# A change to a kernel

A Trainium2 kernel in Tile for eight cores. Each change is traced through the code before it is run; then its result is given, and at the end why.

## The inputs

From the reference program:

~~~python
kernel_name = 'mk_xattn_ffn_d1_seqx_r4_c7e211'
~~~

The reference program's inputs, by name, type and shape, before any split over the cores:

~~~text
x: bfloat16 [4, 512, 1024]
ctx_4096: bfloat16 [4, 64, 1024]
L0_xattn_Wq: bfloat16 [1536, 1024]
L0_xattn_Wk: bfloat16 [384, 1024]
L0_xattn_Wv: bfloat16 [384, 1024]
L0_xattn_Wo: bfloat16 [1024, 1536]
L0_ffn_w_gate: bfloat16 [2752, 1024]
L0_ffn_w_up: bfloat16 [2752, 1024]
L0_ffn_w_down: bfloat16 [1024, 2752]
~~~

## The kernel

This version passes the check below.

~~~python
from contextlib import ExitStack
from concourse import mybir, bass
from concourse.masks import make_identity
from concourse.libnrt import PhysicalAddress, get_dma_mask_from_physical, logical_to_physical_core_id
BF = mybir.dt.bfloat16
F32 = mybir.dt.float32
I8 = mybir.dt.int8
ALU = mybir.AluOpType
AF = mybir.ActivationFunctionType
X = mybir.AxisListType.X
POOL = mybir.EngineType.Pool
SCALE = 96.0 ** -0.5
GROUPS = [list(range(8))]
def input_shard_spec():
    eight = ("core_a", "core_b", "hbm")
    return {
        "x": (("core_a", "core_b"), None, None),
        "ctx_4096": (("core_a", "core_b"), None, None),
        "L0_xattn_Wq": ("hbm", None),
        "L0_xattn_Wk": ("hbm", None),
        "L0_xattn_Wv": ("hbm", None),
        "L0_xattn_Wo": (eight, None),
        "L0_ffn_w_gate": (eight, None),
        "L0_ffn_w_up": (eight, None),
        "L0_ffn_w_down": (eight, None),
    }
def kernel(tc, ins, outs):
    nc = tc.nc
    out = outs[0]
    x, ctx = ins["x"], ins["ctx_4096"]
    Wq, Wk, Wv, Wo = (ins["L0_xattn_" + n] for n in ("Wq", "Wk", "Wv", "Wo"))
    Wg, Wu, Wd = (ins["L0_ffn_w_" + n] for n in ("gate", "up", "down"))
    V, S, G, T = nc.vector, nc.scalar, nc.gpsimd, nc.tensor
    es = ExitStack()
    P0 = es.enter_context(tc.sbuf_pool(name="p0", bufs=1))
    idt = P0.tile([128, 128], BF, name="idt")
    make_identity(nc, idt[:])
    half = P0.tile([128, 1], F32, name="half")
    G.memset(half[:], -0.5)
    gu_all = [P0.tile([128, 8, 8, 344], BF, name="gu_all%d" % i) for i in range(2)]
    x1 = [P0.tile([128, 1024], F32, name="x1_%d" % c) for c in range(2)]
    xqT = [P0.tile([128, 8, 128], BF, name="xqT%d" % c) for c in range(2)]
    sx = [P0.tile([128, 1], F32, name="sx%d" % c) for c in range(2)]
    wsend = [P0.tile([128, 2752], BF, name="ws%d" % i) for i in range(2)]
    dsend = P0.tile([128, 22, 128], BF, name="dsend")
    def ln_stats(pool, src):
        st = pool.tile([128, 12], F32, name="bnst", bufs=3)
        mv = pool.tile([128, 4], F32, name="bnmv", bufs=4)
        V.bn_stats(st[:, 0:6], src[:, 0:512])
        V.bn_stats(st[:, 6:12], src[:, 512:1024])
        V.bn_aggr(mv[:, 0:2], st[:])
        V.tensor_scalar(mv[:, 2:3], mv[:, 1:2], 1e-5, None, ALU.add)
        G.tensor_tensor(mv[:, 3:4], mv[:, 2:3], half[:], ALU.pow)
        return mv
    def ln_norm(mv, src, dst):
        V.tensor_scalar(dst, src, mv[:, 0:1], mv[:, 3:4], ALU.subtract, ALU.mult)
    def absmax_scale(pool, am, s):
        n = s.shape[0]
        inv = pool.tile([128, 1], F32, name="inv", bufs=4)
        V.tensor_scalar(s, am, 1.0 / 127.0, 1e-8, ALU.mult, ALU.max)
        V.reciprocal(inv[0:n, :], s)
        return inv[0:n, :]
    def copy(eng, dst, src):
        if eng == "s":
            S.copy(dst, src)
        else:
            V.tensor_copy(dst, src)
    ae = ExitStack()
    A = ae.enter_context(tc.sbuf_pool(name="att", bufs=1))
    wo_all = A.tile([128, 8, 12, 128], BF, name="wo_all")
    aorecv = [A.tile([128, 1536], BF, name="aorecv%d" % c) for c in range(2)]
    wosend = A.tile([128, 12, 128], BF, name="wosend")
    qT = A.tile([128, 8, 512], BF, name="qT")
    kT = A.tile([128, 2, 576], BF, name="kT")
    v = A.tile([128, 4, 2, 98], BF, name="v")
    vc = A.tile([128, 2, 2, 98], BF, name="vc")
    xo = A.tile([128, 2, 1024], BF, name="xo")
    ee = ExitStack()
    e2 = ExitStack()
    E2 = e2.enter_context(tc.sbuf_pool(name="early2", bufs=1, side="right"))
    L1 = e2.enter_context(tc.sbuf_pool(name="loop", bufs=1, side="right"))
    E = ee.enter_context(tc.sbuf_pool(name="early", bufs=1, side="right"))
    aos = L1.tile([128, 3072], BF, name="aos")
    aosend = [aos[:, q * 768:(q + 1) * 768] for q in range(4)]
    ring = L1.tile([128, 18, 128], BF, name="ring")
    def blk(i, b, n=1):
        p = 2 + b if i % 2 == 0 else (11 + b if b < 7 else b - 7)
        return ring[:, p:p + n, :]
    pe1 = ExitStack()
    PE1 = pe1.enter_context(tc.psum_pool(name="ps1", bufs=1))
    pid = nc.sync.partition_id()
    G.memset(vc[:], 0.0)
    G.memset(vc[0:64, 0, :, 96:97], 1.0)
    G.memset(vc[64:128, 1, :, 96:97], 1.0)
    G.memset(v[:, :, :, 96:97], 1.0)
    G.memset(dsend[:, 21, :], 0.0)
    scratch = gu_all[1][:].rearrange("p r k o -> p (r k o)")
    def slot(i):
        return scratch[:, i * 1024:(i + 1) * 1024]
    def load(a, *parts):
        for (r0, n, w, src) in parts:
            nc.sync.dma_start(out=a[r0:r0 + n, 0:w], in_=src)
        return a
    def bank():
        return PE1.tile([128, 512], F32, name="bk", bufs=8)
    def transpose_blocks(mk, src, rows, dst, ncol=8, evict="s"):
        t = mk()[:].bitcast(BF).rearrange("p (k r) -> p k r", k=8)
        for k in range(ncol):
            T.transpose(t[:, k, 0:rows], src[0:rows, k * 128:(k + 1) * 128], idt[0:rows, 0:rows])
        copy(evict, dst, t[:, 0:ncol, 0:rows])
    xnT = E.tile([128, 8, 640], BF, name="xnT")
    wkT = aos[:, 0:1536].rearrange("p (k r) -> p k r", k=8)
    wvT = aos[:, 1536:3072].rearrange("p (k r) -> p k r", k=8)
    xt, wkv, wq = {}, {}, {}
    def load_x(t):
        xt[t] = load(slot(t), (0, 128, 1024, x[0, t * 128:(t + 1) * 128, :]))
    def load_kv(i, g):
        wkv[2 * i + g] = load(slot(5 + 2 * i + g), (0, 96, 1024, (Wk, Wv)[i][g * 96:(g + 1) * 96, :]))
    def load_q(i):
        g, j = i // 3, i % 3
        r0 = (4 * g + 3) * 96 + 32 * j
        wq[i] = load(slot(9 + i), (0, 96, 1024, Wq[(4 * g + j) * 96:(4 * g + j + 1) * 96, :]), (96, 32, 1024, Wq[r0:r0 + 32, :]))
    gu_nat = [[scratch[:, 16896 + t * 1024:17920 + t * 1024] for t in range(3)],
              [scratch[:, 19968:20992]] + [ring[:, 9 * t:9 * t + 8, :].rearrange("p b t -> p (b t)") for t in range(2)]]
    dn_nat = E2.tile([128, 2752], BF, name="dn")
    wo_nat = scratch[:, 15360:16896]
    def load_gu(wi, t):
        load(gu_nat[wi][t], (0, 128 if t < 2 else 88, 1024, (Wg, Wu)[wi][t * 128:min(344, t * 128 + 128), :]))
    load_x(0)
    load_kv(0, 0)
    load_x(1)
    load_kv(0, 1)
    load_x(2)
    load_q(0)
    load_x(3)
    cx = load(slot(4), (0, 64, 1024, ctx[0]), (64, 64, 1024, ctx[0]))
    load_q(1)
    load_kv(1, 0)
    load_kv(1, 1)
    load_gu(0, 0)
    load_gu(0, 1)
    load_gu(0, 2)
    load_q(2)
    load_gu(1, 0)
    load_q(3)
    load_gu(1, 1)
    load_gu(1, 2)
    load_q(4)
    load_q(5)
    load(dn_nat, (0, 128, 2752, Wd[:, :]))
    load(wo_nat, (0, 128, 1536, Wo[:, :]))
    for c in range(2):
        nc.sync.dma_start(out=xo[:, c, :], in_=x[0, bass.ds((pid % 2) * 128 + c * 256, 128), :])
    def x_trans(t):
        transpose_blocks(bank, xt[t], 128, xnT[:, :, t * 128:(t + 1) * 128], evict="sssv"[t])
    def prep_kv(i, wT, ev):
        for g in range(2):
            transpose_blocks(bank, wkv[2 * i + g], 96, wT[:, :, g * 96:(g + 1) * 96], evict=ev)
    wqT = {}
    wq_store = [xqT[0][:], xqT[1][:], x1[0][:].bitcast(BF)[:, 0:1024].rearrange("p (k r) -> p k r", k=8),
                x1[1][:].bitcast(BF)[:, 0:1024].rearrange("p (k r) -> p k r", k=8)]
    def wq_trans(i):
        wqT[i] = wq_store[i % 4]
        transpose_blocks(bank, wq[i], 128, wqT[i], evict="s")
    qps = {}
    def q_proj(i, mk=None, ks=(0, 8)):
        g, j = i // 3, i % 3
        if ks[0] == 0:
            qps[i] = (mk or bank)()
        ps = qps[i]
        for k in range(*ks):
            T.matmul(ps[:], lhsT=wqT[i][:, k, :], rhs=xnT[:, k, 0:512], start=k == 0, stop=k == 7)
        if ks[1] < 8:
            return
        S.activation(qT[0:96, 4 * g + j, :], ps[0:96, :], AF.Copy, scale=SCALE)
        if i == 3:
            S.activation(qT[32 * j:32 * j + 32, 4 * g + 3, :], ps[96:128, :], AF.Copy, scale=SCALE)
        else:
            V.tensor_scalar(qT[32 * j:32 * j + 32, 4 * g + 3, :], ps[96:128, :], SCALE, None, ALU.mult)
    psc = []
    def k_proj(g):
        if g == 0:
            psc.append(bank())
        ps = bank()
        lt = [wkT[:, k, g * 96:g * 96 + 96] for k in range(8)]
        for k in range(8):
            T.matmul(ps[0:96, :], lhsT=lt[k], rhs=xnT[:, k, 0:512], start=k == 0, stop=k == 7)
        for k in range(8):
            T.matmul(psc[0][0:96, g * 64:g * 64 + 64], lhsT=lt[k], rhs=xnT[:, k, 512:576], start=k == 0, stop=k == 7)
        V.tensor_copy(kT[0:96, g, 0:512], ps[0:96, :])
        if g == 1:
            V.tensor_copy(kT[0:96, :, 512:576], psc[0][0:96, 0:128].rearrange("p (g n) -> p g n", g=2))
    def v_proj(t):
        ps = bank()
        for k in range(8):
            T.matmul(ps[:, 0:192], lhsT=xnT[:, k, t * 128:(t + 1) * 128], rhs=wvT[:, k, :], start=k == 0, stop=k == 7)
        pv = ps[:, 0:192].rearrange("p (g d) -> p g d", g=2)
        if t < 4:
            S.copy(v[:, t, :, 0:96], pv)
        else:
            S.copy(vc[0:64, 0, :, 0:96], pv[0:64])
            S.copy(vc[64:128, 1, :, 0:96], pv[64:128])
    def scales(a, rows, widths):
        am = E.tile([128, 4], F32, name="wam", bufs=4)
        for i, (t, w) in enumerate(zip(a, widths)):
            V.tensor_reduce(out=am[0:rows, i:i + 1], in_=t[0:rows, 0:w], axis=X, op=ALU.max, apply_absolute_value=True)
        if len(a) > 1:
            V.tensor_reduce(out=am[0:rows, 3:4], in_=am[0:rows, 0:len(a)], axis=X, op=ALU.max)
        m = am[0:rows, 3:4] if len(a) > 1 else am[0:rows, 0:1]
        s = am[0:rows, 3:4]
        return s, absmax_scale(E, m, s)
    def requant(a, rows, n, s, inv, eng, qeng=None):
        i8 = E2.tile([128, 1024], I8, name="wi8", bufs=2)
        if qeng is None:
            S.activation(i8[0:rows, 0:n], a[0:rows, 0:n], AF.Copy, scale=inv)
        else:
            qeng.tensor_scalar(i8[0:rows, 0:n], a[0:rows, 0:n], inv, None, ALU.mult)
        dq = E2.tile([128, 1024], BF, name="wdq", bufs=4)
        eng.tensor_scalar(dq[0:rows, 0:n], i8[0:rows, 0:n], s, None, ALU.mult)
        return dq
    dqs = {}
    def quant_gu(wi, t):
        rows = 128 if t < 2 else 88
        a = gu_nat[wi][t]
        s, inv = scales([a], rows, [1024])
        dqs[wi, t] = requant(a, rows, 1024, s, inv, (G, V)[wi])
    def trans_gu(wi, t, mk=None):
        rows = 128 if t < 2 else 88
        snd = wsend[wi][:].rearrange("p (k r) -> p k r", k=8)
        transpose_blocks(mk or bank, dqs[wi, t], rows, snd[:, :, t * 128:t * 128 + rows], evict="sv"[t % 2])
    def trans_wo():
        transpose_blocks(bank, wo_nat[:, 0:1024], 128, wosend[:, 0:8, :], evict="v")
        transpose_blocks(bank, wo_nat[:, 1024:1536], 128, wosend[:, 8:12, :], ncol=4)
    dn = [dn_nat[:, c0:c0 + w] for (c0, w) in ((0, 1024), (1024, 1024), (2048, 704))]
    dns = []
    def scales_dn():
        dns.extend(scales(dn, 128, (1024, 1024, 704)))
    def quant_dn(i):
        w = dn[i].shape[1]
        dqs["d", i] = requant(dn[i], 128, w, dns[0], dns[1], G, G)
    def trans_dn(i):
        dq = dqs["d", i]
        t = mps[1][:].bitcast(BF).rearrange("p (k r) -> p k r", k=8)
        nb = dn[i].shape[1] // 128
        for k in range(nb):
            T.transpose(t[:, k, :], dq[:, k * 128:(k + 1) * 128], idt[:])
        if i == 2:
            T.transpose(t[0:64, nb, :], dq[:, 640:704], idt[:])
        copy("sv"[i % 2], dsend[:, 8 * i:8 * i + nb, :], t[:, 0:nb, :])
        if i == 2:
            S.copy(dsend[0:64, 21, :], t[0:64, nb, :])
    PE_, DVE_, ACT_ = mybir.EngineType.PE, mybir.EngineType.DVE, mybir.EngineType.Activation
    with tc.manual_schedule(engines={PE_, DVE_, POOL}):
        mv = [None] * 4
        mv[0] = ln_stats(E, xt[0])
        mv[1] = ln_stats(E, xt[1])
        prep_kv(0, wkT, "s")
        ln_norm(mv[0], xt[0], xt[0])
        x_trans(0)
        wq_trans(0)
        mv[2] = ln_stats(E, xt[2])
        ln_norm(mv[1], xt[1], xt[1])
        x_trans(1)
        mv[3] = ln_stats(E, xt[3])
        ln_norm(mv[2], xt[2], xt[2])
        transpose_blocks(bank, cx, 128, xnT[:, :, 512:640], evict="v")
        x_trans(2)
        ln_norm(mv[3], xt[3], xt[3])
        x_trans(3)
    region = tc.manual_schedule(engines={PE_, POOL})
    region.__enter__()
    quant_gu(0, 0)
    wq_trans(1)
    k_proj(0)
    quant_gu(0, 1)
    prep_kv(1, wvT, "s")
    k_proj(1)
    quant_gu(0, 2)
    wq_trans(2)
    q_proj(0)
    quant_gu(1, 0)
    wq_trans(3)
    v_proj(0)
    v_proj(1)
    trans_gu(0, 0)
    q_proj(1)
    quant_gu(1, 1)
    trans_gu(0, 1)
    wq_trans(4)
    v_proj(2)
    v_proj(3)
    quant_gu(1, 2)
    q_proj(2)
    trans_gu(0, 2)
    wq_trans(5)
    scales_dn()
    v_proj(4)
    trans_wo()
    trans_gu(1, 0)
    cc_cm = tc.collective(
        replica_groups=GROUPS,
        shared_outs=[wo_all[:], gu_all[0][:], gu_all[1][:], aorecv[0][:], aorecv[1][:]], sems=5)
    cc = cc_cm.__enter__()
    i_wo = cc.remote_dma_broadcast_einops(
        wo_all[:].rearrange("p r k o -> p r (k o)"), wosend[:].rearrange("p k o -> p (k o)"),
        remote_sem=cc.sems[0], repeat="R p f -> S p R f")
    cc.wait_inc(cc.sems[0], i_wo, acquire=[wo_all[:]])
    def bcast_gu(wi):
        inc = cc.remote_dma_broadcast_einops(
            gu_all[wi][:].rearrange("p r k o -> p r (k o)"), wsend[wi][:],
            remote_sem=cc.sems[1 + wi], repeat="R p f -> S p R f")
        cc.wait_inc(cc.sems[1 + wi], inc, acquire=[gu_all[wi][:]])
    bcast_gu(0)
    pe1.close()
    pse = ExitStack()
    PS = pse.enter_context(tc.psum_pool(name="ps2", bufs=1, reuse_waits="tile"))
    pairs = [(q, g, hp) for q, g in ((0, 0), (1, 0), (0, 1), (1, 1), (2, 0), (3, 0), (2, 1), (3, 1)) for hp in range(2)]
    at = {}
    n = len(pairs)
    scs = [PS.tile([128, 1536], F32, name="sc%d" % i) for i in range(2)]
    mps = [PS.tile([128, 512], F32, name="mp%d" % i) for i in range(2)]
    sc = {i: scs[i % 2] for i in range(len(pairs))}
    mp_turn = [0]
    def mp_tile():
        mp_turn[0] ^= 1
        return mps[mp_turn[0]]
    nms = {}
    def maxes(i, e):
        win = sc[i][:, 0:576] if e == 0 else sc[i][:, 960:1536]
        return V.tensor_reduce(out=nms[i][e][:], in_=win, axis=X, op=ALU.max, negate=True)
    def exps(i):
        a = at[i] = E2.tile([128, 1152], BF, name="at", bufs=3)
        for e in range(2):
            win = sc[i][:, 0:576] if e == 0 else sc[i][:, 960:1536]
            exp1[i] = S.activation(a[:, e * 576:(e + 1) * 576], win, AF.Exp, bias=nms[i][e][:])
    def scores(i, fill=None):
        q, g, hp = pairs[i]
        ps = sc[i]
        nms[i] = [E2.tile([128, 1], F32, name="nm%d" % e, bufs=4) for e in range(2)]
        lt = [qT[0:96, 4 * g + 2 * hp + e, q * 128:(q + 1) * 128] for e in range(2)]
        main = [kT[0:96, g, 0:512], kT[0:96, g, 512:576]]
        free = [T.matmul(ps[:, 0:512], lhsT=lt[0], rhs=main[0], start=True, stop=True),
                T.matmul(ps[:, 512:576], lhsT=lt[0], rhs=main[1], start=True, stop=True),
                T.matmul(ps[:, 960:1024], lhsT=lt[1], rhs=main[1], start=True, stop=True)]
        m0 = maxes(i, 0)
        if fill:
            fill()
        last = T.matmul(ps[:, 1024:1536], lhsT=lt[1], rhs=main[0], start=True, stop=True)
        tc.declare_no_dep(last.ins, m0.ins, reason="m0 reads banks 0 and 1, the matmul writes bank 2")
        if i - 2 in evict1:
            for f in free:
                tc.declare_no_dep(f.ins, evict1[i - 2].ins, reason="the copy reads bank 2, the matmul writes banks 0 and 1")
            for f in free[1:] + [last]:
                tc.declare_no_dep(f.ins, evict0[i - 2].ins, reason="the copy reads bank 0, the matmul writes banks 1 and 2")
    evict0, evict1, exp1 = {}, {}, {}
    def trans0(i):
        m0 = sc[i][:].bitcast(BF)[:, 0:768].rearrange("p (b t) -> p b t", b=6)
        for j, b in [(i - 1, 7), (i - 1, 8)] * (i > 0) + [(i, b) for b in range(4)]:
            tr = T.transpose(m0[:, b + 2 if j == i else b - 7, :], at[j][:, b * 128:(b + 1) * 128], idt[:])
            tc.declare_no_dep(tr.ins, exp1[i].ins, reason="the exponential reads banks 1 and 2, the transposes write bank 0")
        if i > 0:
            evict0[i] = S.copy(blk(i - 1, 7, 6) if i % 2 else ring[:, 0:6, :], m0)
        else:
            evict0[i] = S.copy(blk(i, 0, 4), m0[:, 2:6, :])
    def trans1(i):
        nb = 3 if i < n - 1 else 5
        m1 = sc[i][:].bitcast(BF)[:, 2048:2048 + nb * 128].rearrange("p (b t) -> p b t", b=nb)
        for b in range(nb):
            tr = T.transpose(m1[:, b, :], at[i][:, (b + 4) * 128:(b + 5) * 128], idt[:])
            tc.declare_no_dep(tr.ins, evict0[i].ins, reason="the copy reads bank 0, the transposes write bank 2")
        evict1[i] = V.tensor_copy(blk(i, 4, 3), m1[:, 0:3, :])
        tc.declare_no_dep(evict1[i].ins, evict0[i].ins, reason="the copies read different banks")
        if nb == 5:
            V.tensor_copy(blk(i, 7, 2), m1[:, 3:5, :])
    def pvs(i):
        q, g, hp = pairs[i]
        p = mps[0][:, 0:196].rearrange("p (h d) -> p h d", h=2)
        for e in range(2):
            o = p[:, e, 0:97]
            for b in range(4):
                T.matmul(o, lhsT=blk(i, 5 * e + b)[:, 0, :], rhs=v[:, b, g, 0:97], start=b == 0, stop=False)
            T.matmul(o, lhsT=blk(i, 4)[:, 0, :], rhs=vc[:, e, g, 0:97], start=False, stop=True)
        hd = (4 * g + 2 * hp) * 96
        rc = L1.tile([128, 2, 1], F32, name="rc", bufs=4)
        V.reciprocal(rc[:], p[:, :, 96:97])
        V.tensor_tensor(aosend[q][:, hd:hd + 192].rearrange("p (h d) -> p h d", h=2), p[:, :, 0:96],
                        rc[:].to_broadcast([128, 2, 96]), ALU.mult)
    def exchange(c):
        for arm in tc.SwitchCoreId([POOL], n=256):
            r = arm.logical % 8
            h = r % 2
            for tgt, par in ((r ^ 1, 1 - h), (r, h)):
                phys = logical_to_physical_core_id(arm.logical - r + tgt, arm.node_id_4, trn_type="TRN2")
                pa = PhysicalAddress.from_phys(phys, node_id=arm.node_id_4)
                cc.remote_dma(aorecv[c][:, 768 * h:768 * h + 768], aosend[2 * c + par], remote_sem=cc.sems[3 + c],
                              pid=pa.pnc, routing_id=pa.rid,
                              dma_engine_mask=get_dma_mask_from_physical(arm.pa.phys, phys))
        cc.wait_inc(cc.sems[3 + c], 32, acquire=[aorecv[c][:]])
    aoT = {}
    def ao_trans(c, part, mk):
        c0, nb, eng = ((0, 8, "v"), (8, 4, "s"))[part]
        if part == 0:
            aoT[c] = L.tile([128, 12, 128], BF, name="aoT", bufs=2)
        transpose_blocks(lambda: mk[:, 0:512], aorecv[c][:, c0 * 128:(c0 + nb) * 128], 128, aoT[c][:, c0:c0 + nb, :], ncol=nb, evict=eng)
    def wo_half(c, hf, ps, ks=(0, 12)):
        hs = slice(hf * 512, (hf + 1) * 512)
        for kk in range(*ks):
            T.matmul(ps[:, 0:512], lhsT=aoT[c][:, kk, :], rhs=wo_all[:, 4 * hf:4 * hf + 4, kk, :],
                     start=kk == 0, stop=kk == 11)
        if ks[1] == 12:
            V.tensor_tensor(x1[c][:, hs], ps[:, 0:512], xo[:, c, hs], ALU.add)
    xq = {}
    def ln2(c):
        xc = L.tile([128, 1024], F32, name="xc", bufs=1)
        ln_norm(ln_stats(L, x1[c]), x1[c][:], xc[:])
        am = L.tile([128, 1], F32, name="xam", bufs=2)
        V.tensor_reduce(out=am[:], in_=xc[:], axis=X, op=ALU.max, apply_absolute_value=True)
        inv = absmax_scale(L, am[:], sx[c][:])
        i8 = E2.tile([128, 1024], I8, name="wi8", bufs=2)
        S.activation(i8[:], xc[:], AF.Copy, scale=inv)
        xq[c] = wsend[c][:, 0:1024]
        V.tensor_copy(xq[c], i8[:])
    def xq_trans(c, mk):
        transpose_blocks(mk, xq[c], 128, xqT[c][:], evict="v")
    store = [lambda: mps[0], lambda: mps[1]]
    scores(0)
    trans_gu(1, 1, store[1])
    maxes(0, 1)
    exps(0)
    scores(1)
    trans_gu(1, 2, store[0])
    for i in range(3):
        quant_dn(i)
    q_proj(3, store[1])
    region.__exit__(None, None, None)
    filler = {0: lambda: q_proj(4, store[1], (0, 4)), 1: lambda: q_proj(4, None, (4, 8)),
              2: lambda: q_proj(5, store[1]),
              5: lambda: trans_dn(0), 6: lambda: trans_dn(1), 8: lambda: trans_dn(2),
              9: lambda: ao_trans(0, 0, mps[1]), 10: lambda: ao_trans(0, 1, mps[1]),
              11: lambda: wo_half(0, 0, mps[1], (0, 6)), 12: lambda: wo_half(0, 0, mps[1], (6, 12))}
    le = ExitStack()
    with tc.manual_schedule(engines={PE_, DVE_, ACT_}):
        for i in range(n):
            if i + 1 < n:
                maxes(i + 1, 1)
            trans0(i)
            if i + 1 < n:
                exps(i + 1)
            trans1(i)
            if i + 2 < n:
                scores(i + 2, filler.get(i))
            if i > 0:
                pvs(i - 1)
            if i == 4:
                ee.close()
                L = le.enter_context(tc.sbuf_pool(name="late", bufs=1, side="right", reuse_waits="tile"))
            if i == 8:
                exchange(0)
                bcast_gu(1)
        wo_half(0, 1, mps[1], (0, 6))
        pvs(n - 1)
        exchange(1)
        warm = L.tile([128, 1], F32, name="warm")
        S.activation(warm[:], half[:], AF.Silu)
        wo_half(0, 1, mps[1], (6, 12))
        ao_trans(1, 0, scs[1])
        ao_trans(1, 1, mps[0])
        ln2(0)
        wo_half(1, 0, scs[0])
        wo_half(1, 1, scs[1])
        xq_trans(0, lambda: mps[0])
        ln2(1)
    cc_cm.__exit__(None, None, None)
    le.close()
    e2.close()
    pse.close()
    ae.close()
    F = es.enter_context(tc.sbuf_pool(name="ffn", bufs=1, reuse_waits="tile"))
    PF = es.enter_context(tc.psum_pool(name="ps3", bufs=1, reuse_waits="tile"))
    down_all = F.tile([128, 8, 22, 128], BF, name="down_all")
    with tc.collective(replica_groups=GROUPS, shared_outs=[down_all[:]], sems=1) as c2:
        inc = c2.remote_dma_broadcast_einops(
            down_all[:].rearrange("p r k o -> p r (k o)"), dsend[:].rearrange("p k o -> p (k o)"),
            remote_sem=c2.sems[0], repeat="R p f -> S p R f")
        c2.wait_inc(c2.sems[0], inc, acquire=[down_all[:]])
    hq = {}
    def mm_tile():
        return PF.tile([128, 512], F32, name="mm", bufs=2)
    def gate_up(c, extra=None):
        h = F.tile([128, 2752], F32, name="h", bufs=2)
        hm = F.tile([128, 8], F32, name="hm", bufs=2)
        for R in range(8):
            if R == 6 and extra:
                extra()
            ps = PF.tile([128, 1024], F32, name="gu", bufs=3)
            for wi in range(2):
                for k in range(8):
                    T.matmul(ps[:, wi * 512:wi * 512 + 344], lhsT=xqT[c][:, k, :], rhs=gu_all[wi][:, R, k, :],
                             start=k == 0, stop=k == 7)
            sil = F.tile([128, 344], F32, name="sil", bufs=2)
            S.activation(sil[:], ps[:, 0:344], AF.Silu, scale=sx[c][:])
            hs = h[:, R * 344:(R + 1) * 344]
            V.scalar_tensor_tensor(hs, ps[:, 512:856], sx[c][:], sil[:], ALU.mult, ALU.mult)
            V.tensor_reduce(out=hm[:, R:R + 1], in_=hs, axis=X, op=ALU.max, apply_absolute_value=True)
        am = F.tile([128, 1], F32, name="ham", bufs=2)
        sh = F.tile([128, 1], F32, name="sh", bufs=2)
        V.tensor_reduce(out=am[:], in_=hm[:], axis=X, op=ALU.max)
        inv = absmax_scale(F, am[:], sh[:])
        q = F.tile([128, 2816], BF, name="hq", bufs=1)
        G.memset(q[:, 2752:2816], 0.0)
        for (c0, w) in ((0, 1024), (1024, 1024), (2048, 704)):
            i8 = F.tile([128, 1024], I8, name="hi8", bufs=2)
            S.activation(i8[:, 0:w], h[:, c0:c0 + w], AF.Copy, scale=inv)
            V.tensor_copy(q[:, c0:c0 + w], i8[:, 0:w])
        hq[c] = (q, sh)
    hqTs = {}
    def hq_trans(c):
        q = hq[c][0]
        hqT = hqTs[c] = F.tile([128, 22, 128], BF, name="hqT", bufs=2)
        for i, (c0, nb) in enumerate(((0, 8), (8, 8), (16, 6))):
            transpose_blocks(mm_tile, q[:, c0 * 128:(c0 + nb) * 128], 128, hqT[:, c0:c0 + nb, :], ncol=nb, evict="vsv"[i])
    def down(c, widths, done, extra=None):
        hqT, sh = hqTs[c], hq[c][1]
        y = F.tile([128, 1024], BF, name="y", bufs=2)
        c0 = 0
        for p, w in enumerate(widths):
            hs = slice(c0, c0 + w)
            ps = PF.tile([128, 512], F32, name="gu", bufs=3)
            for k in range(22):
                if extra and p == 1 and k == 14:
                    extra()
                T.matmul(ps[:, 0:w], lhsT=hqT[:, k, :], rhs=down_all[:, c0 // 128:(c0 + w) // 128, k, :],
                         start=k == 0, stop=k == 21)
            V.scalar_tensor_tensor(y[:, hs], ps[:, 0:w], sh[:], x1[c][:, hs], ALU.mult, ALU.add)
            done(y, hs)
            c0 += w
    with tc.manual_schedule(engines={mybir.EngineType.PE}):
        gate_up(0, lambda: xq_trans(1, mm_tile))
        gate_up(1, lambda: hq_trans(0))
    fin = gu_all[0][:].rearrange("p r k o -> p (r k o)")[:, 0:16384].rearrange("p (c r d) -> p c r d", c=2, r=8)
    with tc.collective(replica_groups=GROUPS, shared_outs=[fin], sems=7) as c3:
        def send(c, sem):
            def f(y, hs):
                sm = sem.pop(0)
                for arm in tc.SwitchCoreId([POOL], n=256):
                    r = arm.logical % 8
                    phys = logical_to_physical_core_id(arm.logical - r, arm.node_id_4, trn_type="TRN2")
                    pa = PhysicalAddress.from_phys(phys, node_id=arm.node_id_4)
                    full = get_dma_mask_from_physical(arm.pa.phys, phys)
                    bits = [e for e in range(16) if full >> e & 1][:8]
                    c3.remote_dma(fin[:, c, r, hs], y[:, hs], remote_sem=sm, pid=pa.pnc, routing_id=pa.rid,
                                  dma_engine_mask=sum(1 << e for e in bits))
                    if r == 0:
                        c3.wait_inc(sm, 64, acquire=[fin[:, c, :, hs]])
                for par in range(2):
                    dst = out.rearrange("b (t p) d -> p t b d", p=128)[:, 2 * c + par, :, hs]
                    eng = nc.scalar if par and c and hs.stop == 1024 else nc.sync
                    eng.dma_start(out=dst, in_=fin[:, c, par:8:2, hs])
            return f
        with tc.manual_schedule(engines={mybir.EngineType.PE}):
            down(0, (512, 512), send(0, list(c3.sems[0:2])), lambda: hq_trans(1))
            down(1, (256, 256, 256, 128, 128), send(1, list(c3.sems[2:7])))
    es.close()
~~~

## The check

Each version is built for the chip and then run in the instruction-level simulator with its race detector on. The run must end, and the outputs must be finite and agree with the reference within bounds. A version can fail by a data race, a semaphore race, a deadlock, NaN or inf, wrong values, a read of memory that it has not written, or a refusal by the build. The simulator fills memory that was never written with NaN and refuses most reads of bytes that still belong to an earlier tile. Tile gives a tile its slot at its first write; tiles of one tag take their slots in the order in which the code first writes them, while other ready work may be reordered; a deadlock over slots is found when the kernel is built. The race detector takes semaphore waits and drains, with what follows from them, as order. Queue order serves between TensorE's matmuls and transposes, except in the row-tile case below; on another engine it does not order a compute instruction's write after an earlier compute instruction's read, whatever the distance. It also counts as data races, when nothing orders them, two engines on one PSUM bank and 32-partition quadrant, reads included; two matmuls from different row tiles of one tiling mode into one bank and quadrant; and two Pool instructions in which different Q7 cores both read or both write the same 16 partitions, the cores being counted from each operand's start partition. A wait on an engine's compute instruction covers its earlier compute instructions. Most reads of SBUF or PSUM bytes last written under another tensor's name are refused, padding included.

## Change 1, to the kernel above

~~~diff
--- before.py
+++ after.py
@@ -347,12 +347,13 @@
             fill()
         last = T.matmul(ps[:, 1024:1536], lhsT=lt[1], rhs=main[0], start=True, stop=True)
         tc.declare_no_dep(last.ins, m0.ins, reason="m0 reads banks 0 and 1, the matmul writes bank 2")
+        maxes(i, 1)
         if i - 2 in evict1:
             for f in free:
                 tc.declare_no_dep(f.ins, evict1[i - 2].ins, reason="the copy reads bank 2, the matmul writes banks 0 and 1")
             for f in free[1:] + [last]:
                 tc.declare_no_dep(f.ins, evict0[i - 2].ins, reason="the copy reads bank 0, the matmul writes banks 1 and 2")
-    evict0, evict1, exp1 = {}, {}, {}
+    evict0, evict1, exp1, rcs = {}, {}, {}, {}
     def trans0(i):
         m0 = sc[i][:].bitcast(BF)[:, 0:768].rearrange("p (b t) -> p b t", b=6)
         for j, b in [(i - 1, 7), (i - 1, 8)] * (i > 0) + [(i, b) for b in range(4)]:
@@ -380,11 +381,14 @@
             for b in range(4):
                 T.matmul(o, lhsT=blk(i, 5 * e + b)[:, 0, :], rhs=v[:, b, g, 0:97], start=b == 0, stop=False)
             T.matmul(o, lhsT=blk(i, 4)[:, 0, :], rhs=vc[:, e, g, 0:97], start=False, stop=True)
+        rcs[i] = L1.tile([128, 2, 1], F32, name="rc", bufs=4)
+        V.reciprocal(rcs[i][:], p[:, :, 96:97])
+    def norm(i):
+        q, g, hp = pairs[i]
+        p = mps[0][:, 0:196].rearrange("p (h d) -> p h d", h=2)
         hd = (4 * g + 2 * hp) * 96
-        rc = L1.tile([128, 2, 1], F32, name="rc", bufs=4)
-        V.reciprocal(rc[:], p[:, :, 96:97])
         V.tensor_tensor(aosend[q][:, hd:hd + 192].rearrange("p (h d) -> p h d", h=2), p[:, :, 0:96],
-                        rc[:].to_broadcast([128, 2, 96]), ALU.mult)
+                        rcs[i][:].to_broadcast([128, 2, 96]), ALU.mult)
     def exchange(c):
         for arm in tc.SwitchCoreId([POOL], n=256):
             r = arm.logical % 8
@@ -425,7 +429,6 @@
     store = [lambda: mps[0], lambda: mps[1]]
     scores(0)
     trans_gu(1, 1, store[1])
-    maxes(0, 1)
     exps(0)
     scores(1)
     trans_gu(1, 2, store[0])
@@ -436,17 +439,20 @@
     filler = {0: lambda: q_proj(4, store[1], (0, 4)), 1: lambda: q_proj(4, None, (4, 8)),
               2: lambda: q_proj(5, store[1]),
               5: lambda: trans_dn(0), 6: lambda: trans_dn(1), 8: lambda: trans_dn(2),
-              9: lambda: ao_trans(0, 0, mps[1]), 10: lambda: ao_trans(0, 1, mps[1]),
-              11: lambda: wo_half(0, 0, mps[1], (0, 6)), 12: lambda: wo_half(0, 0, mps[1], (6, 12))}
+              10: lambda: ao_trans(0, 0, mps[1]), 11: lambda: ao_trans(0, 1, mps[1]),
+              12: lambda: wo_half(0, 0, mps[1], (0, 6)), 13: lambda: wo_half(0, 0, mps[1], (6, 12))}
     le = ExitStack()
     with tc.manual_schedule(engines={PE_, DVE_, ACT_}):
         for i in range(n):
-            if i + 1 < n:
-                maxes(i + 1, 1)
             trans0(i)
             if i + 1 < n:
                 exps(i + 1)
             trans1(i)
+            if i > 1:
+                norm(i - 2)
+            if i == 9:
+                exchange(0)
+                bcast_gu(1)
             if i + 2 < n:
                 scores(i + 2, filler.get(i))
             if i > 0:
@@ -454,11 +460,10 @@
             if i == 4:
                 ee.close()
                 L = le.enter_context(tc.sbuf_pool(name="late", bufs=1, side="right", reuse_waits="tile"))
-            if i == 8:
-                exchange(0)
-                bcast_gu(1)
+        norm(n - 2)
         wo_half(0, 1, mps[1], (0, 6))
         pvs(n - 1)
+        norm(n - 1)
         exchange(1)
         warm = L.tile([128, 1], F32, name="warm")
         S.activation(warm[:], half[:], AF.Silu)
~~~

### Trace

1. The diff, hunk by hunk.
 - `scores(i)` gains `maxes(i, 1)` after `last`: a DVE read of `sc[i][:, 960:1536]` (banks 1 and 2) and a write of the `nm1` tile.
 - A dict `rcs` is added beside `exp1`.
 - `pvs(i)` keeps the matmuls and the reciprocal into `rcs[i]` (tag `rc`, 4 bufs). A new `norm(i)` holds the multiply from `mps[0]` into `aosend[q]`.
 - `maxes(0, 1)` is removed before the loop.
 - The four fillers on `mps[1]` move from 9..12 to 10..13.
 - `maxes(i + 1, 1)` is removed from the loop. `norm(i - 2)` is added after `trans1(i)`. `exchange(0)` and `bcast_gu(1)` move from the end of iteration 8 to iteration 9, before `scores(11)`.
 - After the loop come `norm(n - 2)` and, behind `pvs(n - 1)`, `norm(n - 1)`.

2. Does every pair get its second max once, before its exponential? n = 16. `scores(0)` and `scores(1)` run before the loop, and iteration i calls `scores(i+2)` for i = 0..13, so pairs 0..15 are covered. `exps(0)` follows `scores(0)`, and `exps(i+1)` in iteration i follows `scores(i+1)` from iteration i-1. `exps(15)` in iteration 14 follows `scores(15)` in 13. `nms[i]` is set at the top of `scores(i)`, before both maxes.

3. Can `m1(i)` read too early, or meet another engine in its banks? It reads columns 960:1024, written by `free[2]`, and 1024:1536, written by `last`. Both precede it in the text and no `declare_no_dep` names it. `exps(i)` for e = 0 reads 0:576, touching bank 1, and comes later in the text. That pair keeps its tracked bank dependency. `evict0[i-2]` may still read bank 0 under the waived edges, but `m1` reads only banks 1 and 2. In the loop `exps(i+1)` works on the other `scs` tile.

4. Do the waived edges rely on the old place of `m1`? Take the write into bank 1 by `free[1]` of pair i+2. Earlier readers there are m0, m1 and both exponentials of pair i. aside, `trans1(i)` transposes columns 512:1152 of `at[i]`, so PE has waited for `exp1[i]`, and the two exponentials used the biases from m0 and m1. `last` keeps its edge to `evict1[i]`, the DVE copy of bank 2, and a wait on it covers the older `m1(i)`. `free[0]` keeps `evict0[i]`, behind the exponentials on ACT. Each stated reason still matches the banks.

5. Can the fixed queues form a cycle? Middle trip i = 6:
 - PE: `trans0(6)`, `trans1(6)`, `free(8)`, the filler `trans_dn(1)`, `last(8)`, `pvs(5)`.
 - DVE: `evict1(6)`, `norm(4)`, `m0(8)`, filler evictions, `m1(8)`, `reciprocal(5)`.
 - ACT: `evict0(6)`, `exps(7)`, then any filler copy.

 `m1(8)` waits for `last(8)`, which waits for `evict1(6)`, earlier on DVE. `exps(7)` waits for `m1(7)` from iteration 5. `pvs(5)` waits for `norm(4)`, which stands behind `evict1(6)` only, and that waits for `trans1(6)`, earlier on PE. Filler evictions wait for filler matmuls, issued before `last(8)`. Every edge points backwards in the text, so no cycle forms.

6. Is `mps[0]` intact when `norm` reads it? `pvs(0)` runs in iteration 1, `norm(0)` in iteration 2 after `trans1(2)`, then `pvs(1)` overwrites. In iteration 15, `norm(13)` precedes `pvs(14)`; `norm(14)` follows the loop, before `pvs(15)`, and `norm(15)` follows that. In between, PE touches `scs` tiles or `mps[1]`: `q_proj(4, store[1], ...)`, its continuation in `qps[4]`, `q_proj(5, store[1])`, `trans_dn` on `mps[1]`, the moved fillers on `mps[1]` and `wo_half(0, 1, mps[1], (0, 6))`. `ao_trans(1, 1, mps[0])` comes after `norm(15)`. The next PE write has a tracked write-after-read edge to `norm`.

7. Does the e = 1 group of `pvs` damage e = 0? The Trainium skill's PSUM page says `first_mm` clears bits over the bank, not data. The e = 0 group is complete when e = 1 starts, so columns 0:97 keep their sums while `norm` is delayed.

8. Tag lifetimes. `rc`: in iteration i, `rcs[i-1]` is written after `norm(i-2)`, so about one tile is live against 4 slots. `nm1` is written one step earlier; pair i+2 takes the slot of pair i-2, whose exponential ran in iteration i-3. `at` with 3 slots is unchanged: `at[i+1]` replaces `at[i-2]`, last read in `trans0(i-1)`. No space is added.

9. Is `norm` legal? The VectorE operands are one PSUM tensor (`p`) and one SBUF broadcast (`rcs[i]`), with output in SBUF, all from partition 0. Only one tensor input lies in PSUM, as that page requires.

10. Are `aosend[0]` and `aosend[1]` complete when `exchange(0)` sends them? Pairs 0..7 carry q in {0, 1}. The last, pair 7, is written by `norm(7)` in iteration 9, which the text puts before `if i == 9`. Later pairs write q = 2, 3, columns 1536 upward, clear of the sent 0:1536. Pair 15 completes q = 3 in `norm(15)`, before `exchange(1)`. Leaving the send at 8 would have missed pair 7; the move fits the delay.

11. Does the receive side follow? `ao_trans(0, 0)` is in the filler of iteration 10, after `exchange(0)` and its `wait_inc(..., 32, acquire=...)`. Two DMAs of 16 reach each core, from itself and its partner, giving 32. A core's PE first waits on remote data in iteration 10, while its own send depends on `norm(7)` in iteration 9, so partners cannot starve each other. `bcast_gu(1)` still follows `exchange(0)` on Pool; its source `wsend[1]` is rewritten only in `ln2(1)`.

12. Do all moved fillers run? Keys 10..13 need i + 2 < 16; key 13 calls `scores(15)`. On `mps[1]` the order is `trans_dn(2)` at 8, `ao_trans` at 10 and 11, `wo_half(0, 0)` at 12 and 13 (k 0..5, then 6..11), and `wo_half(0, 1)` after the loop. No user falls inside the split group. `L` opens at i = 4 and `aoT` is first taken at 10.

13. Does the Pool switch now cut through waived edges? It stands between `evict0(9)`/`evict1(9)` and `scores(11)`. The old place separated `exp1[9]` from `trans0(9)`, also a waived pair, and those waivers remain true by bank. The builder's handling of the block is not printed; nothing printed turns the new place into a cycle or missing order.

14. Weighing: the riskiest new access is the late `norm` read of `mps[0]`, with the send of `aosend` behind it. It is closed by `norm(i - 2)` standing before `pvs(i - 1)`, and by `if i == 9` after `norm(7)`. The early `m1` reads only banks ordered by tracked edges. No fault was found, so the forecast is that the version runs through with right values.

Verdict before the run: it passes the check (chance of passing: 88 in 100).

### Result

The version passed the check.

## Why change 1 passed

A near version failed with a data race:

~~~text
concourse.bass_interp.WorkerRaceCondition: Worker process crashed during simulation: 1 (exit code 1), 2 (exit code 1), 3 (exit code 1), 6 (exit code 1), 7 (exit code 1), 8 (exit code 1)
Worker 1 raised bass_rust.RaceCondition: Multi-core race on aorecv0_119: prior op issued by core 0, current op issued by core 0 (detected on core 0)
READ(aorecv0_119) without proper synchronization with prior op WRITE(aorecv0_119) that updates collective_3_88 to 16, but this READ only waited on collective_3_88 >= 0.
[cut]
~~~

From that version to this one:

~~~diff
--- before.py
+++ after.py
@@ -440,6 +440,6 @@
               2: lambda: q_proj(5, store[1]),
               5: lambda: trans_dn(0), 6: lambda: trans_dn(1), 8: lambda: trans_dn(2),
-              9: lambda: ao_trans(0, 0, mps[1]), 10: lambda: ao_trans(0, 1, mps[1]),
-              11: lambda: wo_half(0, 0, mps[1], (0, 6)), 12: lambda: wo_half(0, 0, mps[1], (6, 12))}
+              10: lambda: ao_trans(0, 0, mps[1]), 11: lambda: ao_trans(0, 1, mps[1]),
+              12: lambda: wo_half(0, 0, mps[1], (0, 6)), 13: lambda: wo_half(0, 0, mps[1], (6, 12))}
     le = ExitStack()
     with tc.manual_schedule(engines={PE_, DVE_, ACT_}):
@@ -451,4 +451,7 @@
             if i > 1:
                 norm(i - 2)
+            if i == 9:
+                exchange(0)
+                bcast_gu(1)
             if i + 2 < n:
                 scores(i + 2, filler.get(i))
@@ -458,7 +461,4 @@
                 ee.close()
                 L = le.enter_context(tc.sbuf_pool(name="late", bufs=1, side="right", reuse_waits="tile"))
-            if i == 9:
-                exchange(0)
-                bcast_gu(1)
         norm(n - 2)
         wo_half(0, 1, mps[1], (0, 6))
~~~

Delaying the multiply moves the last write of `aosend[1]`: pair 7 is now finished by `norm(7)` in iteration 9. The send had to move too, with its declaration still ahead of the readers, and that is where the change could most easily have broken.

The printed order holds at both ends. In iteration 9, `norm(i - 2)` stands before `exchange(0)`, so both halves are complete when sent. `exchange(0)` then declares `cc.wait_inc(cc.sems[3 + c], 32, acquire=[aorecv[c][:]])`. By the settled rule, that call executes nothing and makes this core's later accesses of `aorecv[0]` wait. The first reader, `ao_trans(0, 0, mps[1])`, is now key 10, one iteration later.

The near version kept that reader at key 9, inside `scores(11, filler.get(9))`, and called `exchange(0)` only at the end of iteration 9. The read was traced before the declaration and received no wait. The message says so: a READ of `aorecv0_119` waited on `collective_3_88 >= 0`, against a WRITE that updates it to 16. The reading instruction is not named; likely it is a transpose of `ao_trans(0, 0)`. Either moving the declaration ahead of `scores` or moving the readers to 10 would put the declaration first; this version does both, and neither edit alone was run.

`mps[0]` also survives the delay, because `norm(i - 2)` precedes `pvs(i - 1)`.

The trace in hindsight. The forecast was right. Step 11 decided it: it placed `ao_trans(0, 0)` in iteration 10, after `exchange(0)` and its `wait_inc`, while step 10 placed `norm(7)` ahead of the send. Step 4 has one false count: "`trans1(i)` transposes columns 512:1152 of `at[i]`". With `nb = 3` for i < 15 it transposes 512:896; 512:1152 holds only for i = 15. The conclusion stands, since the second exponential writes 576:1152 and overlaps both ranges. Step 3 also says that `evict0[i-2]` may still read bank 0 when `m1(i)` reads. It cannot: `free[0]` keeps its edge to that copy and stands first on PE, so `free[2]` and `last`, and with them `m1(i)`, come after the copy. The banks differ in any case, so nothing rests on it. Step 13 left the builder's handling of `SwitchCoreId` inside the scheduled region open; the pass settles that the new place builds and runs clean in the simulator, and says nothing of the chip.

To carry over. When a delayed write moves a remote send inside an unrolled loop, check that the last write of the source stands before the send, and that `wait_inc` with its `acquire=` is traced before the first read of the receive buffer, including reads hidden in filler callbacks.
